# A change to a kernel

A Trainium2 kernel in raw Bass. Each change is traced through the code before it is run; then its result is given, and at the end why.

## The inputs

From the reference program:

~~~python
kernel_name = 'mk_seq_postln_d2_jaxref_r4_20e1a7'
~~~

The reference program's inputs, by name, type and shape:

~~~text
L0_attn_x: float32 [16, 512, 256]
L0_attn_conv_w: float32 [256, 4]
L0_attn_wq: float32 [256, 128]
L0_attn_wkg: float32 [256, 128]
L0_attn_wv: float32 [256, 256]
L0_attn_wg: float32 [256, 256]
L0_attn_bg: float32 [256]
L0_attn_wout: float32 [256, 256]
L0_attn_aug_balance: float32 [128]
L0_ffn_w_g: float32 [8, 256]
L0_ffn_c_fc: float32 [8, 256, 1024]
L0_ffn_c_proj: float32 [8, 1024, 256]
L1_attn_ln1_g: float32 [256]
L1_attn_ln1_b: float32 [256]
L1_attn_ln2_g: float32 [256]
L1_attn_ln2_b: float32 [256]
L1_attn_rms_in_w: float32 [256]
L1_attn_Wq: float32 [256, 256]
L1_attn_Wk: float32 [256, 256]
L1_attn_Wv: float32 [256, 512]
L1_attn_conv_q_w: float32 [256, 4]
L1_attn_conv_k_w: float32 [256, 4]
L1_attn_conv_v_w: float32 [512, 4]
L1_attn_Wa: float32 [256, 4]
L1_attn_dt_bias: float32 [4]
L1_attn_A_log: float32 [4]
L1_attn_Wb: float32 [256, 4]
L1_attn_Wg: float32 [256, 512]
L1_attn_o_norm_w: float32 [128]
L1_attn_Wo: float32 [512, 256]
L1_attn_W2: float32 [256, 256]
L1_attn_b2: float32 [256]
L1_ffn_fc1_A: float32 [64, 256, 64]
L1_ffn_fc1_B: float32 [64, 64, 1024]
L1_ffn_fc2_A: float32 [64, 1024, 64]
L1_ffn_fc2_B: float32 [64, 64, 256]
L1_ffn_fc1_logits: float32 [64]
L1_ffn_fc2_logits: float32 [64]
~~~

## The kernel

This version passes the check below. Parts that the changes do not touch are left out, as marked.

~~~python
from contextlib import ExitStack
import concourse.bass as bass
from concourse import mybir
F32 = mybir.dt.float32
I32 = mybir.dt.int32
U32 = mybir.dt.uint32
ALU = mybir.AluOpType
ACT = mybir.ActivationFunctionType
AX_X = mybir.AxisListType.X
P = 128
B, L, D = 16, 512, 256
NTOK = B * L
# ... lines 13 to 18 left out
MB = 256
NBLK = (NTOK * TOPK + EXPERTS * (MB - 1)) // MB
SLOTS = NBLK * MB
BLK = 512
# ... lines 23 to 51 left out
        ins = nc.vector.bn_stats(stats[:, t, :], z[:, t, :])
# ... lines 53 to 55 left out
        ins = nc.vector.bn_aggr(agg[:, t, :], stats[:, t, :])
# ... lines 57 to 60 left out
        ins = nc.vector.tensor_scalar(out[:, t, :], z[:, t, :], agg[:, t, 0:1], rstd[:, t:t + 1],
                                      ALU.subtract, ALU.mult)
# ... lines 63 to 71 left out
def route(nc, logits, slot_token, expert_of, get_at, weight, logits1, a1, b1, logits2, a2, b2, w1_out, w2_out):
# ... lines 73 to 76 left out
    with ExitStack() as ctx:
# ... lines 78 to 81 left out
        before = sb("before", [P, P])
# ... lines 83 to 126 left out
        with nc.Block() as block:
            @block.sync
            def _(sp):
# ... lines 130 to 134 left out
                def primitives(row, base, src_a, src_b, used, landed):
                    with sp.Fori(0, KT // DEEP) as t:
                        for u in range(DEEP):
                            for half in range(2):
                                k = sp.value_load(idx[row:row + 1, bass.ds(t * (2 * DEEP) + 2 * u + half, 1)], min_val=0, max_val=PRIM - 1)
                                rows = slice(half * RANK, (half + 1) * RANK)
                                if half == 0:
# ... lines 142 to 166 left out
            def _(act):
# ... lines 168 to 172 left out
                for n, landed, scaled, used in ((0, in1, scaled1, used1), (1, in2, scaled2, used2)):
# ... lines 174 to 178 left out
                    for m in range(4):
                        dst = w1s[:, m // 2, (m % 2) * 512:(m % 2) * 512 + 512] if n == 0 else \
                            w2s[:, 2 * m:2 * m + 2, :].rearrange("p a d -> p (a d)")
                        nc.scalar.copy(dst, acc[m][:]).then_inc(acc_out, 1)
            @block.tensor
            def _(pe):
                mm = nc.tensor.matmul
                def count(k):
                    pe.wait_ge(picked, k + 1)
                    pe.wait_ge(cst, 5)
                    flat = oh[k][:].rearrange("p t e -> p (t e)")
                    mm(p_before[k][:], before[:], flat, start=True, stop=True)
                    mm(p_total[k][:], ones[:, 0:P], flat, start=True, stop=True).then_inc(counted, 1)
# ... lines 192 to 213 left out
                for n, row in ((0, 0), (1, ROW2)):
                    for half in range(2):
                        ins = mm(acc[n][half * 64:half * 64 + 64, 0:KT], one[row:row + 1, :], ew[row:row + 1, half:SEL:2], start=True, stop=True)
# ... lines 217 to 223 left out
                for g in range(2 * NT // RING):
# ... lines 225 to 228 left out
                    elif g >= 7:
# ... lines 230 to 234 left out
            def _(dve):
# ... lines 236 to 270 left out
                flat = lambda x: x.rearrange("p e t -> p (e t)")
                dve.wait_ge(counted, 2)
                for k in range(2):
                    link(v.tensor_copy(total[k][:], p_total[k][:].rearrange("p (t e) -> p e t", e=EXPERTS)))
                    link(v.tensor_tensor_scan(flat(upto[:]), flat(nottile0[:]), flat(total[k][:]), 0.0, ALU.mult, ALU.add))
# ... lines 276 to 320 left out
def experts_mlp(nc, x_rows, slot_token, expert_of, w_in, w_out, out_rows):
    RT = MB // P
    J = FT // 2
    with ExitStack() as ctx:
        sb, ps, sem = opener(nc, ctx, "moe")
        two = lambda name, shape: [sb(f"{name}{i}", shape) for i in range(2)]
        ident = sb("ident", [P, P])
# ... lines 328 to 335 left out
        tp_ps = ps("tp", [P, DT, MB])
# ... lines 337 to 350 left out
        with nc.Block() as block:
# ... lines 352 to 368 left out
            def _(pool):
# ... lines 370 to 377 left out
                identity_tile(nc, pool, ident, id0, id1)
# ... lines 379 to 382 left out
                def step(n, u, h, one=True, second=True, third=True):
# ... lines 384 to 386 left out
                    dst = out_rows[bass.ds(n * MB, MB), :].rearrange("(t p) d -> p t d", p=P)
                    pool.wait_ge(o_ready, n + 1)
                    pool.dma_start(dst, osb[:]).then_inc(o_stored, 16)
# ... lines 390 to 394 left out
            def _(pe):
                def turn(n):
                    pe.wait_ge(x_in, n * (16 * RT) + 16 * RT)
                    for c in range(DT):
                        for t in range(RT):
                            ins = nc.tensor.transpose(tp_ps[:, c, t * P:(t + 1) * P], xin[t][:, c * P:(c + 1) * P], ident[:])
# ... lines 401 to 434 left out
            def _(act):
# ... lines 436 to 441 left out
                def turned(n):
                    act.wait_ge(x_turned, n + 1)
                    nc.scalar.copy(xT[:], tp_ps[:]).then_inc(xT_ready, 1)
# ... lines 445 to 469 left out
def mlp(nc, x_rows, w_in, w_out, out_rows, experts, blocks, gated_norm):
    RT = BLK // P
    with ExitStack() as ctx:
        sb, ps, sem = opener(nc, ctx, "ffn" if gated_norm else "moe")
        ident = sb("ident", [P, P])
# ... lines 475 to 482 left out
        tp_ps = [ps(f"tp{n}", [P, BLK]) for n in range(DT)]
# ... lines 484 to 502 left out
        with nc.Block() as block:
# ... lines 504 to 528 left out
            def _(pool):
                identity_tile(nc, pool, ident, id0, id1)
# ... lines 531 to 534 left out
                with pool.Fori(0, n_blocks) as n:
                    dst = out_rows[bass.ds(n * BLK, BLK), :].rearrange("(t p) d -> p t d", p=P)
# ... lines 537 to 544 left out
                    pool.dma_start(dst, osb[:]).then_inc(o_stored, 16)
# ... lines 546 to 548 left out
            def _(pe):
                def turn(n):
                    pe.wait_ge(x_in, n * 16 + 16)
                    pe.wait_ge(xT_ready, 2 * n + 1)
                    for c in range(DT):
                        for t in range(RT):
                            ins = nc.tensor.transpose(tp_ps[c][:, t * P:(t + 1) * P], xin[:, t, c * P:(c + 1) * P], ident[:])
# ... lines 556 to 586 left out
            def _(act):
                act.nop().then_inc(o_ready, 2)
                act.wait_ge(x_turned, 1)
                for c in range(DT):
                    nc.scalar.copy(xT[:, c, :], tp_ps[c][:]).then_inc(xT_ready, 1)
                with act.Fori(0, n_blocks) as n:
# ... lines 593 to 603 left out
                    for c in range(DT):
                        nc.scalar.copy(xT[:, c, :], tp_ps[c][:]).then_inc(xT_ready, 1)
# ... lines 606 to 632 left out
def linear_attention(nc, x_rows, xT_rows, conv_w, wq, wkg, wv, wg, bg, wout, aug_bal, w_gate, x1_rows, logits_out):
    with ExitStack() as ctx:
        sb, ps, sem = opener(nc, ctx, "gla")
        two = lambda name, shape: [sb(f"{name}{i}", shape) for i in range(2)]
        ident = sb("ident", [P, P])
# ... lines 638 to 688 left out
            def wait(name, n):
                assert 1 <= n <= per[name], name
                eng.wait_ge(s[name], b * per[name] + n)
            def done(name, n, ins):
                ins.then_inc(s[name], 1)
                wait(name, n)
            return wait, done
        flat = lambda x: x.rearrange("p a b -> p (a b)")
# ... lines 697 to 707 left out
        with nc.Block() as block:
            @block.sync
            def _(sp):
                for tile, src in ((cw, conv_w.rearrange("(t p) k -> p t k", p=P)), (wq_s, wq.rearrange("(t p) n -> p t n", p=P)),
                                  (wkg_s, wkg.rearrange("(t p) n -> p t n", p=P)), (wout_s, wout.rearrange("(t p) n -> p t n", p=P)),
                                  (wgate_s, w_gate.rearrange("(t p) n -> p t n", p=P))):
                    sp.dma_start(tile[:], src).then_inc(w_in, 16)
# ... lines 715 to 718 left out
                def load_x(b, u):
                    src = xT_rows[bass.ds(b * D, D), :].rearrange("(t p) l -> p t l", p=P)
                    sp.dma_start(xp[u][:, :, 3:3 + L], src).then_inc(x_in[u], 16)
                def load_res(b):
                    src = x_rows[bass.ds(b * L, L), :].rearrange("(t p) d -> p t d", p=P)
                    sp.dma_start(xres[:], src).then_inc(xres_in, 16)
# ... lines 725 to 742 left out
            def _(pool):
                cst = Chain(pool, pool_step)
                identity_tile(nc, pool, ident, id0, id1)
# ... lines 746 to 755 left out
                for half in range(2):
                    part = causal[rows(half), :].rearrange("p (h i) -> p h i", h=GH)
# ... lines 758 to 764 left out
                with pool.Fori(0, B) as b:
                    wait, _ = waiter(pool, b)
                    dst = x1_rows[bass.ds(b * L, L), :].rearrange("(t p) d -> p t d", p=P)
# ... lines 768 to 776 left out
                    pool.dma_start(dst, x1[:]).then_inc(x1_stored, 16)
# ... lines 778 to 785 left out
            def _(dve):
# ... lines 787 to 793 left out
                setup(v.memset(flat(Ab[:]), 0.0))
# ... lines 795 to 811 left out
                def gates(b):
# ... lines 813 to 816 left out
                    Chain(dve, gate_step, b)(v.tensor_tensor_scan(flat(G[:]), flat(notstart[:]), g[:], 0.0, ALU.mult, ALU.add))
# ... lines 818 to 828 left out
                def products(part, b, u):
                    wait, done = waiter(dve, b)
                    if part == 0:
                        wait("q", 1)
                        wait("E", 1)
                        done("qt", 1, tt(qt[:], flat(eR[:]), qs[:], ALU.mult))
                        wait("E", 2)
                        done("qhat", 1, tt(qhat[u][:], flat(eG[:]), qs[:], ALU.mult))
# ... lines 837 to 839 left out
                        done("aw", 1, tt(aw[:], qs[:], flat(k_[:]), ALU.mult))
# ... lines 841 to 852 left out
                def masked(t, b, u):
# ... lines 854 to 861 left out
                    elif t < TT - 1:
                        done("kvr", t + 1, tt(flat(kvm[:]), pKV[:], flat(blockmask[:]), ALU.mult))
# ... lines 864 to 874 left out
                def head_norm(part, b, u):
# ... lines 876 to 881 left out
                    elif part == 1:
# ... lines 883 to 886 left out
                    elif part == 2:
# ... lines 888 to 893 left out
                def tail(part, b):
                    wait, done = waiter(dve, b)
                    if part == 0:
                        dve.wait_ge(xres_in, b * 16 + 16)
                        for h in range(2):
                            wait("y", h + 1)
                            done("z", h + 1, tt(flat(z[:, 2 * h:2 * h + 2, :]), (pV, pW)[h][:], flat(xres[:, 2 * h:2 * h + 2, :]), ALU.add))
                        row_spread(nc, Chain(dve, tail_step, b * 2), z, stats, agg, var, TT, s["lnvar"], hold)
                    elif part == 1:
# ... lines 903 to 964 left out
            def _(act):
                a_op, copy = nc.scalar.activation, nc.scalar.copy
                def silu(b, u):
# ... lines 968 to 971 left out
                    done("xc", 1, a_op(flat(xc[:]), flat(yc[:]), ACT.Silu))
# ... lines 973 to 979 left out
                def squares(b, u):
                    wait, done = waiter(act, b)
                    wait("om", 1)
                    done("sq", 1, a_op(flat(sq[:]), flat(o[u][:]), ACT.Square))
                def exponents(part, b, u):
                    wait, done = waiter(act, b)
                    if part == 0:
                        wait("gg", 1)
                        done("ek", 1, a_op(ab[:], g[:], ACT.Exp))
                        done("k", 1, a_op(flat(k_[:]), ab[:], ACT.Copy, scale=-1.0, bias=1.0))
                        wait("D", 1)
                        done("E", 1, a_op(flat(eR[:]), flat(eR[:]), ACT.Exp))
                        done("E", 2, a_op(flat(eG[:]), flat(G[:]), ACT.Exp))
                        wait("D", 2)
                        done("E", 3, a_op(flat(khat[:]), flat(khat[:]), ACT.Exp))
# ... lines 995 to 1006 left out
                def values(t, b, u):
                    wait, done = waiter(act, b)
                    wait("vg", t + 1)
                    done("v", t + 1, copy(vg[u][:, t, :], (pV, pW)[t % 2][:]))
                def keys(b, u):
                    wait, done = waiter(act, b)
                    wait("kdp", 1)
                    for c in range(2):
                        done("kd", c + 1, copy(kd[u][rows(c), :, c, :], pA[rows(c), :].rearrange("p (t k) -> p t k", t=TT)))
                def turned(b, ps_name, name, dst):
                    wait, done = waiter(act, b)
                    wait(ps_name, 1)
                    for c in range(DT):
                        done(name, c + 1, copy(dst[:, c, :], (pA, pB)[c][:]))
# ... lines 1021 to 1024 left out
                def own(b, u):
                    wait, done = waiter(act, b)
                    wait("av", 1)
                    done("sig", 1, a_op(flat(sig[u][:]), flat(sig[u][:]), ACT.Tanh, scale=0.5))
# ... lines 1029 to 1063 left out
            def _(pe):
                mm, tp = nc.tensor.matmul, nc.tensor.transpose
# ... lines 1066 to 1082 left out
                def values(t, b):
# ... lines 1084 to 1086 left out
                    elif later(b, 1):
# ... lines 1088 to 1092 left out
                def scores(t, b, u):
# ... lines 1094 to 1099 left out
                    elif later(b, 0):
# ... lines 1101 to 1116 left out
                def outputs(t, b, u):
# ... lines 1118 to 1123 left out
                    elif later(b, 0):
# ... lines 1125 to 1134 left out
                def turn(src, name):
                    for c in range(DT):
                        for t in range(TT):
                            ins = tp((pA, pB)[c][:, t * P:(t + 1) * P], src[:, t, c * P:(c + 1) * P], ident[:])
                    mark(name, ins)
                def keys(b):
# ... lines 1141 to 1145 left out
                    for t in range(TT):
                        ins = tp(pA[:, t * P:(t + 1) * P], khat[:, 2 * t:2 * t + 2, :].rearrange("p c l -> p (c l)"), ident[:])
# ... lines 1148 to 1157 left out
                def tail(part, b, free):
# ... lines 1159 to 1169 left out
                    elif part == 1:
# ... lines 1171 to 1180 left out
                    elif part == 2:
# ... lines 1182 to 1231 left out
DH, KD, VD = 4, 64, 128
# ... lines 1233 to 1239 left out
def delta_rule(nc, x1_rows, slots_out, get_at, weight, ln1_g, ln1_b, rms_w, wq, wk, wv, conv_q, conv_k, conv_v, wa, dt_bias, a_log, wb, wg,
               o_norm, wo, ln2_g, ln2_b, w2, b2, x2_rows, hT_rows, blocks_out, blocks_in, x3_rows):
    with ExitStack() as ctx:
# ... lines 1243 to 1248 left out
        ident = sb("ident", [P, P])
# ... lines 1250 to 1266 left out
        got = [[sb(f"got{u}_{k}", [P, D]) for k in range(TOPK)] for u in range(TT)]
        ix = [sb(f"ix{u}", [P, TOPK], U32) for u in range(TT)]
        fz, xn, x2 = sb("fz", [P, TT, D]), sb("xn", [P, TT, D]), sb("x2", [P, TT, D])
        scr = sb("scr", [P, HV])
        sq = sb("sq", [P, TT, 2 * HK])
        ss = sb("ss", [P, TT])
        hT, hTg, h2T = sb("hT", [P, DT, L]), sb("hTg", [P, DT, L]), sb("h2T", [P, DT, L])
        y = sb("y", [P, 4, L])
        qk = sb("qk", [P, TT, 2, DH, KD])
        kb = sb("kb", [P, TT, DH, KD])
        kc = sb("kc", [P, 2, DH, KD])
        vn = sb("vn", [P, TT, DH, VD])
        v0, v1 = sb("v0", [P, 2, DH, VD]), two("v1_", [P, 2, DH, VD])
        gt = sb("gt", [P, TT, HV])
        XT0, XT1 = sb("XT0", [P, 6, 2 * P]), two("XT1_", [P, 6, 2 * P])
        t1, zr, z2, bt, sp_, a_, am = (sb(n, [P, TT, DH]) for n in ("t1", "zr", "z2", "bt", "sp", "a", "am"))
        ssq = sb("ssq", [P, 32])
        DT_, QD, U = ([sb(f"{n}{i}", [P, DH, P]) for i in range(k)] for n, k in (("DT", 2), ("QD", TT), ("U", TT)))
        Y = [sb(f"Y{i}", [P, DH, HP]) for i in range(2)]
        gam, gbn = two("gam", [P, 2, TT, DH]), two("gbn", [P, TT, DH])
        kd = sb("kd", [P, TT, DH, KD])
        R, QSe, dl = sb("R", [P, DH, VD]), sb("QSe", [P, DH, VD]), sb("dl", [P, DH, VD])
        S = sb("S", [P, H2, 2, VD])
        ov = sb("ov", [P, G])
        orr = sb("orr", [P, G])
        n1, xa, x3 = (sb(n, [P, TT, D]) for n in ("n1", "xa", "x3"))
        stats, agg, var, rstd = ([sb(f"{n}{i}", [P, TT] + w) for i in range(2)]
                                 for n, w in (("stats", [6]), ("agg", [2]), ("var", []), ("rstd", [])))
        o = sb("o", [P, TT, HV])
        bank = [ps(f"bank{n}", [P, 512]) for n in range(8)]
# ... lines 1297 to 1302 stand in the diff
                   gp=TT, gt=TT, aB=TT, DT=TT, kk=TT, na=TT, qd=TT, kd=TT, gs=1, gx=1, gb=1, rst=TT,
                   z=INV, T=MERGED, ut=INV, U=INV, y=INV, Ye=INV, Uf=TT, vmade=2, S=TT + 1, ks=TT, R=TT, qse=TT, dl=TT, de=TT, su=TT,
                   op=TT, o=TT, osq=TT, ov=1, orr=1, og=DH, oT=DH, oTe=DH, en=2, xe=2, tl_var=2, tl_rstd=2, n2=1, xa=1, n2T=2,
                   h2T=2, y2=2, yb=2, ge=1, x3=1)
        s = {n: sem("s_" + n) for n in per}
        w_in, aprep = sem("w_in"), sem("aprep")
        x1_in, got_in, got_used, ix_ready, gather = (sem(n) for n in "x1_in got_in got_used ix_ready gather".split())
        xn_stored, hT_stored, x2_in, hTg_in, x3_stored = (sem(n) for n in "xn_stored hT_stored x2_in hTg_in x3_stored".split())
        n_out, w_blk, v_out, t_in, base_step = (sem(n) for n in "n_out w_blk v_out t_in base_step".split())
        mix_step, ln_step, aff_step, cv_step, l2_step, soft_step, qk_step, gate_step, tail_step, last_step, res_step = (
            sem(n + "_step") for n in "mix ln aff cv l2 soft qk gate tail last res".split())
        id0, id1, cst, ready = sem("id0"), sem("id1"), sem("cst"), sem("ready")
        def waiter(eng, b):
            def wait(name, n):
                assert 1 <= n <= per[name], name
                eng.wait_ge(s[name], b * per[name] + n)
            def done(name, n, ins):
                ins.then_inc(s[name], 1)
                wait(name, n)
            return wait, done
        flat = lambda x: x.rearrange("p a b -> p (a b)")
        heads = lambda x: x.rearrange("p (h n) -> p h n", h=DH)
        later = lambda b, n: not isinstance(b, int) or b > n
        tokens = lambda t: slice(t * P, (t + 1) * P)
        half_tokens = lambda t: slice((t % 2) * P, (t % 2 + 1) * P)
        x_of = lambda t, u: XT0 if t < 2 else XT1[u]
        rows_of = lambda lv: slice(0, P) if lv < LEVELS - 1 else slice(HP, P)
        v_of = lambda t, u: (v0 if t < 2 else v1[u])[:, t % 2, :, :]
        def starts(period):
            period(-2, 0, ln=True)
            period(-1, 1, front=True, ln=True)
            period(0, 0, here=True, front=True, ln=True)
            period(1, 1, here=True, front=True, ln=True, past=True)
        def ends(period):
            period(B - 2, 0, here=True, front=True, past=True, end=True)
# ... lines 1338 to 1340 left out
        def loop(eng, period):
            starts(period)
            with eng.Fori(0, (B - 4) // 2) as i:
                for u in range(2):
                    period(i * 2 + 2 + u, u, here=True, front=True, ln=True, past=True, end=True)
            ends(period)
        with nc.Block() as block:
            @block.sync
            def _(sp):
# ... lines 1350 to 1354 left out
                for dst, src in ((wqkv[:, :, 0:HK], chan(wq)), (wqkv[:, :, HK:2 * HK], chan(wk)), (wqkv[:, :, 2 * HK:], chan(wv)),
# ... lines 1356 to 1359 left out
                    sp.dma_start(dst, src).then_inc(w_in, 16)
                with nc.allow_non_contiguous_dma(reason="a few hundred channel scales"):
                    for dst, src in ((rw[:], col(rms_w)), (g2[:], col(ln2_g)), (bb2[:], col(ln2_b)), (onw[:], col(o_norm))):
                        sp.dma_start(dst, src).then_inc(w_in, 16)
# ... lines 1364 to 1383 left out
                def period(b, u, here=False, front=False, ln=False, past=False, end=False):
                    if ln and later(b, -2):
                        src = by_row(x1_rows, b + 2)
                        sp.wait_ge(s["hT_ps"], b + 2)
                        sp.dma_start(fz[:], src).then_inc(x1_in, 16)
                    if here:
                        send_blocks(0, b)
                    if here:
                        return_blocks(0, b)
                        src = by_part(hT_rows, b)
# ... lines 1394 to 1396 left out
                        sp.dma_start(hTg[:], src).then_inc(hTg_in, 16)
                    if ln:
                        dst = by_row(x2_rows, b + 2)
                        sp.wait_ge(s["xn"], b + 3)
                        sp.dma_start(dst, xn[:]).then_inc(xn_stored, 16)
                    if here:
                        send_blocks(1, b)
                    if end:
                        dst = by_row(x3_rows, b - 2)
                        sp.wait_ge(s["x3"], b - 1)
                        sp.dma_start(dst, x3[:]).then_inc(x3_stored, 16)
                    if here:
                        return_blocks(1, b)
                        src = by_row(x2_rows, b)
# ... lines 1411 to 1413 left out
                        sp.dma_start(x2[:], src).then_inc(x2_in, 16)
                    if ln:
                        dst = by_part(hT_rows, b + 2)
                        sp.wait_ge(s["hT"], b * 2 + 6)
                        sp.dma_start(dst, hT[:]).then_inc(hT_stored, 16)
# ... lines 1419 to 1421 left out
            def _(pool):
# ... lines 1423 to 1435 left out
                identity_tile(nc, pool, ident, id0, id1)
                pool.wait_ge(id1, 1)
                def constants():
# ... lines 1439 to 1444 left out
                    for lv in range(BASE, LEVELS - 1):
                        half, blocks = 1 << lv, P // (2 << lv)
                        m = level[:, lv - BASE, :].rearrange("p (m n) -> p m n", n=half)
                        link(nc.gpsimd.affine_select(out=m, in_=m, compare_op=ALU.is_ge, fill=0.0, base=-half,
                                                     pattern=[[-2 * half, blocks], [0, half]], channel_multiplier=1))
                        link(nc.gpsimd.affine_select(out=m, in_=m, compare_op=ALU.is_gt, fill=0.0, base=2 * half,
                                                     pattern=[[2 * half, blocks], [0, half]], channel_multiplier=-1))
# ... lines 1452 to 1458 left out
                    nc.gpsimd.tensor_copy(id4[:], ident[:].unsqueeze(1).broadcast_to([P, DH, P])).then_inc(ready, 1)
                def power(b, src, out, gate, gate_n, name, width):
                    wait, _ = waiter(pool, b)
                    wait(gate, gate_n)
                    nc.gpsimd.tensor_tensor(out, src, mhalf[:, 0:width], ALU.pow).then_inc(s[name], 1)
# ... lines 1464 to 1477 left out
                def period(b, u, here=False, front=False, ln=False, past=False, end=False):
# ... lines 1479 to 1490 left out
                    if front:
# ... lines 1492 to 1504 left out
            def _(dve):
                v = nc.vector
                tt, stt, ts = v.tensor_tensor, v.scalar_tensor_tensor, v.tensor_scalar
                def weights_ready():
# ... lines 1509 to 1512 left out
                    wo_link(ts(flat(wo_s[:]), flat(wo_s[:]), onw[:, 0:1], None, ALU.mult))
# ... lines 1514 to 1558 left out
                def conv(n, b):
# ... lines 1560 to 1562 left out
                    for d in range(1, 4):
                        ins = stt(y[:, n % 4, d:L], bank[FRONT[n % 2]][:, 0:L - d], cw[:, n, 3 - d:4 - d], y[:, n % 4, d:L], ALU.mult, ALU.add)
# ... lines 1565 to 1580 left out
                def rates(part, b):
                    wait, done = waiter(dve, b)
                    link = Chain(dve, soft_step, b * 13)
                    if part == 0:
                        wait("ab_ps", 1)
                        ab = bank[FRONT[0]][:, 0:TT * 2 * DH].rearrange("p (t n) -> p t n", t=TT)
# ... lines 1587 to 1613 left out
                def values_beta(half, b, u):
                    wait, done = waiter(dve, b)
                    wait("te", NP_)
                    two = slice(2 * half, 2 * half + 2)
                    done("vb", half + 1, tt((v0, v1[u])[half][:], vn[:, two, :, :], bt[:, two, :].unsqueeze(3).broadcast_to([P, 2, DH, VD]), ALU.mult))
                def scan(pair, b):
                    wait, done = waiter(dve, b)
                    for t in (2 * pair, 2 * pair + 1):
# ... lines 1622 to 1625 left out
                        elif later(b, 0):
                            dve.wait_ge(s["kd"], (b - 1) * TT + t + 3)
                        done("DT", t + 1, v.tensor_tensor_scan(flat(DT_[i][:]), bank[CHUNK[i]][:], flat(id4[:]), 0.0, ALU.mult, ALU.add))
# ... lines 1629 to 1641 left out
                def merge(lv, t, b):
                    wait, done = waiter(dve, b)
                    i, half = t % 2, 1 << lv
# ... lines 1645 to 1650 left out
                    first = T[:, i, :, :].rearrange("p h (m k n) -> p h m k n", k=2, n=half)[:, :, :, 0, :]
                    mask = level[:, lv - BASE, :].rearrange("p (m n) -> p m n", n=half).unsqueeze(1)
                    done("T", turn_of(t, lv - BASE, LEVELS - 1 - BASE), v.copy_predicated(first, mask.broadcast_to([P, DH, HP // half, half]),
                                                               z.rearrange("p h (m n) -> p h m n", n=half)))
# ... lines 1655 to 1657 left out
                def chunk(t, part, b, u):
# ... lines 1659 to 1664 left out
                    elif part == 2:
# ... lines 1666 to 1672 left out
                def gated(half, b):
                    wait, done = waiter(dve, b)
                    link = Chain(dve, gate_step, b * 2)
                    link.n = half
                    wait("osq", 2 * half + 2)
                    wait("gt", 2 * half + 2)
                    two = slice(2 * half, 2 * half + 2)
# ... lines 1680 to 1684 left out
                def residual(p, b):
# ... lines 1686 to 1689 left out
                    done("xe", p + 1, tt(flat(xa[:, 2 * p:2 * p + 2, :]), bank[MIX[p]][:], flat(x2[:, 2 * p:2 * p + 2, :]), ALU.add))
# ... lines 1691 to 1697 left out
                def bias(p, b):
# ... lines 1699 to 1702 left out
                    done("yb", p + 1, tt(x3[:, 2 * p:2 * p + 2, :], bank[SIDE][:].rearrange("p (t d) -> p t d", t=2),
# ... lines 1704 to 1714 left out
                def period(b, u, here=False, front=False, ln=False, past=False, end=False):
# ... lines 1716 to 1718 left out
                    for slot in range(2 * (LEVELS + 1)):
# ... lines 1720 to 1727 left out
                        if front and 1 <= slot <= NP_:
# ... lines 1729 to 1731 left out
                        if slot == 15:
                            if front:
# ... lines 1734 to 1758 left out
                        if slot == 7 and front:
                            lengths(b + 1)
                        if slot == 9 and front:
                            rates(0, b + 1)
                            unit(b + 1)
                        if slot == 10 and front:
# ... lines 1765 to 1774 left out
                        if slot == 13 and front:
# ... lines 1776 to 1779 left out
                        if slot == 14 and front:
# ... lines 1781 to 1787 left out
            def _(act):
                a_op, copy = nc.scalar.activation, nc.scalar.copy
# ... lines 1790 to 1798 left out
                def turned(b):
# ... lines 1800 to 1803 left out
                    for c in range(DT):
                        done("hT", c + 1, a_op(hT[:, c, :], bank[FRONT[c]][:], ACT.Copy, scale=rw[:, c:c + 1]))
                def tap(n, b):
                    wait, done = waiter(act, b)
                    wait("pj", n + 1)
                    done("tap", n + 1, a_op(y[:, n % 4, :], bank[FRONT[n % 2]][:], ACT.Copy, scale=cw[:, n, 3:4]))
                def conv_silu(n, b):
                    wait, done = waiter(act, b)
                    wait("cv", n + 1)
                    done("si", n + 1, a_op(y[:, n % 4, :], y[:, n % 4, :], ACT.Silu))
                def spread_out(n, b):
                    wait, done = waiter(act, b)
                    wait("tk", n + 1)
                    src = bank[FRONT[n % 2]][:].rearrange("p (t c) -> p t c", t=TT)
                    if n < 4:
                        dst = qk[:, :, n // 2, 2 * (n % 2):2 * (n % 2) + 2, :].rearrange("p t h d -> p t (h d)")
                    else:
                        dst = vn[:, :, n - 4, :]
                    done("te", n + 1, copy(dst, src))
                def rates(part, b, u):
                    wait, done = waiter(act, b)
                    if part == 0:
                        wait("ab", 1)
                        done("beta", 1, a_op(bt[:], bt[:], ACT.Sigmoid))
                        done("abs", 1, a_op(sp_[:], t1[:], ACT.Abs))
                        done("abs", 2, a_op(sp_[:], sp_[:], ACT.Exp, scale=-1.0))
                    else:
                        wait("g_in", 1)
                        done("a", 1, a_op(a_[:], sp_[:], ACT.Exp))
                        wait("gs", 1)
                        done("gx", 1, a_op(gam[u][:].rearrange("p a t h -> p (a t h)"), bank[FRONT[1]][:, 0:2 * G], ACT.Exp))
                def channels(half, b, u):
                    wait, done = waiter(act, b)
                    dst = (XT0, XT1[u])[half]
# ... lines 1838 to 1844 stand in the diff
                    wait("DT", t + 1)
                    for h in range(DH):
                        ins = a_op(kd[:, t, h, :], k_of[:, h, :], ACT.Copy, scale=DT_[t % 2][:, h, P - 1:P])
                    done("kd", t + 1, ins)
                def squares_qk(b):
                    _, done = waiter(act, b)
                    done("qsq", 1, a_op(sq[:].rearrange("p t n -> p (t n)"), qk[:].rearrange("p t a h d -> p (t a h d)"), ACT.Square))
                def unit_o(h, b):
                    wait, done = waiter(act, b)
                    act.wait_ge(gate_step, b * 2 + 2)
                    wait("orr", 1)
                    for t in range(TT):
                        part = o[:, t, h * VD:(h + 1) * VD]
                        ins = a_op(part, part, ACT.Copy, scale=orr[:, t * DH + h:t * DH + h + 1])
                    done("og", h + 1, ins)
                def keep_keys(b):
                    _, done = waiter(act, b)
                    done("kc", 1, copy(kc[:], qk[:, 2:4, 1, :, :]))
                def gate(t, b):
                    wait, done = waiter(act, b)
                    wait("gp", t + 1)
                    done("gt", t + 1, a_op(gt[:, t, :], bank[SIDE][:], ACT.Silu))
                def squares(t, b):
                    wait, done = waiter(act, b)
                    wait("o", t + 1)
                    for h in range(DH):
                        ins = a_op(scr[:, h * VD:(h + 1) * VD], o[:, t, h * VD:(h + 1) * VD], ACT.Square,
                                   accum_out=ov[:, t * DH + h:t * DH + h + 1])
                    done("osq", t + 1, ins)
                def chunk(t, part, b, u):
# ... lines 1875 to 1880 left out
                    elif part == 1:
                        wait("dl", t + 1)
                        done("de", t + 1, copy(dl[:], heads(bank[CHUNK[0]][:])))
# ... lines 1884 to 1887 left out
                def half_level(lv, t, b):
# ... lines 1889 to 1891 left out
                    done("U", n, copy(U[t][:], heads(bank[UT][:])))
                    wait("y", n)
                    done("Ye", n, copy(Y[i][rows_of(lv), :, :], bank[YZ[i]][rows_of(lv), 0:DH * HP].rearrange("p (h c) -> p h c", h=DH)))
                def turned_o(c, b):
                    wait, done = waiter(act, b)
                    wait("oT", c + 1)
                    done("oTe", c + 1, copy(y[:, c, :], bank[TURN_O[c]][:]))
                def turned_n(c, b):
                    wait, done = waiter(act, b)
                    wait("n2T", c + 1)
                    done("h2T", c + 1, a_op(h2T[:, c, :], bank[SIDE][:], ACT.Identity, scale=g2[:, c:c + 1], bias=bb2[:, c:c + 1]))
                def gelu(b):
                    wait, done = waiter(act, b)
                    wait("yb", 2)
                    done("ge", 1, a_op(flat(x3[:]), flat(x3[:]), ACT.Gelu))
                def period(b, u, here=False, front=False, ln=False, past=False, end=False):
# ... lines 1908 to 1910 left out
                    for slot in range(2 * (LEVELS + 1)):
# ... lines 1912 to 1928 left out
                        if front and 2 <= slot <= NP_ + 1:
# ... lines 1930 to 1937 left out
                        if front and 1 <= slot <= NP_:
# ... lines 1939 to 1943 left out
                        if front and slot == 6:
# ... lines 1945 to 1947 left out
                        if front and slot < NP_:
# ... lines 1949 to 1955 left out
                        if front and slot == 9:
# ... lines 1957 to 1962 left out
                        if front and slot == 11:
                            rates(1, b + 1, w)
                        if front and slot == 12:
                            channels(0, b + 1, w)
                        if front and slot == 13:
                            channels(1, b + 1, w)
# ... lines 1969 to 1977 left out
            def _(pe):
                pe.wait_ge(w_in, 16 * 20)
                pe.wait_ge(id1, 1)
                mm, tp = nc.tensor.matmul, nc.tensor.transpose
                def mark(name, ins):
                    ins.then_inc(s[name], 1)
                def turn_h(b):
                    wait, _ = waiter(pe, b)
                    wait("h", 1)
                    for c in range(DT):
                        for t in range(TT):
                            ins = tp(bank[FRONT[c]][:, tokens(t)], fz[:, t, c * P:(c + 1) * P], ident[:])
                    mark("hT_ps", ins)
                def project(n, b):
                    wait, _ = waiter(pe, b)
                    wait("hT", 2) if n < 2 else wait("te", n - 1)
                    for c in range(DT):
                        ins = mm(bank[FRONT[n % 2]][:], wqkv[:, c, n * P:(n + 1) * P], hT[:, c, :], start=(c == 0), stop=(c == DT - 1))
                    mark("pj", ins)
                def to_tokens(n, b):
                    wait, _ = waiter(pe, b)
                    wait("si", n + 1)
                    for t in range(TT):
                        ins = tp(bank[FRONT[n % 2]][:, tokens(t)], y[:, n % 4, tokens(t)], ident[:])
                    mark("tk", ins)
                def rates(b):
                    wait, _ = waiter(pe, b)
                    wait("te", NP_ - 1)
                    for t in range(TT):
                        for c in range(DT):
# ... lines 2008 to 2014 stand in the diff
                        wait("qn", 1)
# ... lines 2016 to 2030 stand in the diff
                    if t == 0:
                        pe.wait_ge(hTg_in, b * 16 + 16)
                    else:
                        wait("gt", t)
                    for c in range(DT):
                        ins = mm(bank[SIDE][:], hTg[:, c, tokens(t)], wg_s[:, c, :], start=(c == 0), stop=(c == DT - 1))
                    mark("gp", ins)
                def chunk(t, part, b, u):
                    wait, _ = waiter(pe, b)
                    X, at = x_of(t, u), half_tokens(t)
                    if part == 0:
                        wait("S", t + 1)
                        for n in range(H2):
                            mm(bank[CHUNK[0]][:, 2 * n * VD:2 * (n + 1) * VD], X[:, 2 + n, at], flat(S[:, n, :, :]), start=True, stop=True)
                        if t > 0:
                            wait("o", t)
                        for n in range(H2):
                            ins = mm(bank[CHUNK[1]][:, 2 * n * VD:2 * (n + 1) * VD], X[:, n, at], flat(S[:, n, :, :]), start=True, stop=True)
                        mark("ks", ins)
                    elif part == 1:
                        wait("Uf", t + 1)
                        wait("R", t + 1)
                        for h in range(DH):
                            ins = mm(bank[CHUNK[0]][:, h * VD:(h + 1) * VD], U[t][:, h, :], R[:, h, :], start=True, stop=True)
                        mark("dl", ins)
                    else:
                        wait("kd", t + 1)
                        wait("de", t + 1)
                        for h in range(DH):
                            r = slice((h % 2) * KD, (h % 2 + 1) * KD)
# ... lines 2061 to 2066 left out
                def spread_rates(pair, b):
                    wait, _ = waiter(pe, b)
                    wait("am", 1)
                    for t in (2 * pair, 2 * pair + 1):
                        for h in range(DH):
                            ins = mm(bank[CHUNK[t % 2]][:, h * P:(h + 1) * P], am[:, t, h:h + 1].broadcast_to([P, P]), ident[:],
                                     start=True, stop=True)
                        mark("aB", ins)
                def reach(b):
# ... lines 2076 to 2079 left out
                    mm(bank[FRONT[1]][:, 0:G], upto[:], rates_in, start=True, stop=True)
                    mark("gs", mm(bank[FRONT[1]][:, G:2 * G], ones[:], rates_in, start=True, stop=True))
                def key_products(pair, b, u):
                    wait, _ = waiter(pe, b)
                    wait("qkT", 3 * pair + 3)
                    for t in (2 * pair, 2 * pair + 1):
                        X, at = x_of(t, u), half_tokens(t)
                        if pair:
                            wait("Uf", t - 1)
                        for h in range(DH):
                            r, n, dst = slice((h % 2) * KD, (h % 2 + 1) * KD), h // 2, bank[KKB[t % 2][h % 2]]
                            mm(dst[:, n * P:(n + 1) * P], X[r, 2 + n, at], X[r, 4 + n, at], start=True, stop=True)
                            ins = mm(dst[:, (2 + n) * P:(3 + n) * P], X[r, 2 + n, at], X[r, n, at], start=True, stop=True)
                        mark("kk", ins)
                def first_half(lv, t, b):
                    wait, _ = waiter(pe, b)
                    i, half = t % 2, 1 << lv
# ... lines 2097 to 2103 left out
                    for h in range(DH):
                        ins = tp(bank[UT][:, h * P:(h + 1) * P], T[:, i, h, :], ident[:])
                    mark("ut", ins)
                    for h in range(DH):
                        first = T[:, i, h, :].rearrange("p (m k n) -> p m k n", k=2, n=half)[:, :, 0, :]
                        ins = mm(bank[YZ[i]][rows_of(lv), h * HP:(h + 1) * HP].rearrange("p (m n) -> p m n", n=half),
# ... lines 2110 to 2123 left out
                def turn_o(c, b):
                    wait, _ = waiter(pe, b)
                    wait("og", c + 1)
                    for t in range(TT):
                        ins = tp(bank[TURN_O[c]][:, tokens(t)], o[:, t, c * P:(c + 1) * P], ident[:])
                    mark("oT", ins)
                def mix_out(p, b):
                    wait, _ = waiter(pe, b)
                    wait("oTe", DH)
                    for t in (2 * p, 2 * p + 1):
                        for c in range(DH):
                            ins = mm(bank[MIX[p]][:, (t % 2) * D:(t % 2 + 1) * D], y[:, c, tokens(t)], wo_s[:, c, :],
                                     start=(c == 0), stop=(c == DH - 1))
                    mark("en", ins)
                def turn_n(c, b):
                    wait, _ = waiter(pe, b)
                    wait("h2T", c) if c else wait("n2", 1)
                    for t in range(TT):
                        ins = tp(bank[SIDE][:, tokens(t)], n1[:, t, c * P:(c + 1) * P], ident[:])
                    mark("n2T", ins)
                def dense(p, b):
                    wait, _ = waiter(pe, b)
                    wait("yb", 1) if p else wait("h2T", 2)
                    for t in (2 * p, 2 * p + 1):
                        for c in range(DT):
                            ins = mm(bank[SIDE][:, (t % 2) * D:(t % 2 + 1) * D], h2T[:, c, tokens(t)], w2_s[:, c, :],
                                     start=(c == 0), stop=(c == DT - 1))
                    mark("y2", ins)
                def period(b, u, here=False, front=False, ln=False, past=False, end=False):
                    w = 1 - u
                    if isinstance(b, int) and b == -1:
                        pe.wait_ge(ready, 1)
# ... lines 2156 to 2163 stand in the diff
                            first_half(lv, 2 * pair, b)
                        t, part = CHUNK_AT.get(slot, (None, None))
                        if t is not None and t >= 2 and past:
                            if slot == 0 and here:
                                pe.wait_ge(s["DT"], b * TT + 2)
                            chunk(t, part, b - 1, w)
                        if t is not None and t < 2 and here:
                            if slot == 9:
                                pe.wait_ge(s["DT"], b * TT + TT)
                            chunk(t, part, b, u)
                        if here and lv < 0:
                            if slot == 0 and past:
                                pe.wait_ge(s["Uf"], b * TT)
                            if slot == 0 and end:
                                pe.wait_ge(s["yb"], (b - 1) * 2)
                            key_products(pair, b, u)
                        if slot == 7 and here:
                            if past:
                                pe.wait_ge(s["o"], b * TT)
                            spread_rates(1, b)
                        if slot == 15 and front:
                            if here:
# ... lines 2186 to 2196 stand in the diff
                            if here:
                                pe.wait_ge(s["qd"], b * TT + TT)
                            for c in range(DH - 1):
                                turn_o(c, b - 1)
                        if front and 2 <= slot <= NP_ + 1:
                            to_tokens(slot - 2, b + 1)
                        if here and lv >= BASE:
                            second_half(lv, 2 * pair, b)
                            second_half(lv, 2 * pair + 1, b)
                        if past and 1 <= slot <= TT:
                            if slot == 1 and here:
                                pe.wait_ge(s["qd"], b * TT + 2)
                            elif slot == 1 and end:
                                pe.wait_ge(s["yb"], (b - 1) * 2)
                            gate(slot - 1, b - 1)
                        if front and slot < NP_:
                            project(slot, b + 1)
                        if past and slot == 9:
                            turn_o(DH - 1, b - 1)
                        if front and slot == 11:
                            reach(b + 1)
# ... lines 2218 to 2224 stand in the diff
                            if front:
                                pe.wait_ge(s["qkT"], (b + 2) * 6)
                            turn_h(b + 2)
                        if past and slot == 15:
                            dense(1, b - 1)
                loop(pe, period)
INPUTS = dict(
    L0_attn_x=(B, L, D), L0_attn_conv_w=(D, 4), L0_attn_wq=(D, DK_ALL), L0_attn_wkg=(D, DK_ALL), L0_attn_wv=(D, D),
    L0_attn_wg=(D, D), L0_attn_bg=(D,), L0_attn_wout=(D, D), L0_attn_aug_balance=(DK_ALL,),
    L0_ffn_w_g=(EXPERTS, D), L0_ffn_c_fc=(EXPERTS, D, FF), L0_ffn_c_proj=(EXPERTS, FF, D),
    L1_attn_ln1_g=(D,), L1_attn_ln1_b=(D,), L1_attn_ln2_g=(D,), L1_attn_ln2_b=(D,), L1_attn_rms_in_w=(D,),
    L1_attn_Wq=(D, DH * KD), L1_attn_Wk=(D, DH * KD), L1_attn_Wv=(D, DH * VD), L1_attn_conv_q_w=(DH * KD, 4),
    L1_attn_conv_k_w=(DH * KD, 4), L1_attn_conv_v_w=(DH * VD, 4), L1_attn_Wa=(D, DH), L1_attn_dt_bias=(DH,),
    L1_attn_A_log=(DH,), L1_attn_Wb=(D, DH), L1_attn_Wg=(D, DH * VD), L1_attn_o_norm_w=(VD,), L1_attn_Wo=(DH * VD, D),
    L1_attn_W2=(D, D), L1_attn_b2=(D,),
    L1_ffn_fc1_A=(PRIM, D, RANK), L1_ffn_fc1_B=(PRIM, RANK, FF), L1_ffn_fc2_A=(PRIM, FF, RANK),
    L1_ffn_fc2_B=(PRIM, RANK, D), L1_ffn_fc1_logits=(PRIM,), L1_ffn_fc2_logits=(PRIM,))
def build_program(nc, a, out_rows):
    scratch = lambda name, rows, cols: nc.dram_tensor(name, (rows, cols), F32).ap()
    x1_rows, x3_wide = scratch("token_rows", NTOK, D), scratch("mixed_rows", NTOK + BLK, D)
    x3_rows = x3_wide[0:NTOK, :]
    logits = scratch("router_logits", NTOK, EXPERTS)
    x2_rows, hT_rows = scratch("normed_rows", NTOK, D), scratch("channel_rows", B * P, DT * L)
    blocks = (2 * DH, P // SUB_, SUB_, SUB_)
    blocks_out, blocks_in = (nc.dram_tensor(name, blocks, F32).ap() for name in ("blocks_out", "blocks_in"))
    slots_out = scratch("slots_out", SLOTS, D)
    w1, w2 = scratch("ffn_w1", D, FF), scratch("ffn_w2", FF, D)
    linear_attention(nc, a["x_rows"], a["xT_rows"], *[a["L0_attn_" + n] for n in
                     ("conv_w", "wq", "wkg", "wv", "wg", "bg", "wout", "aug_balance")], a["w_gate"], x1_rows, logits)
    with ExitStack() as ctx:
# ... lines 2255 to 2264 left out
def kernel(**inputs):
# ... lines 2266 to 2282 left out
    out_rows = nc.dram_tensor("out_rows", (NTOK, D), F32, kind="ExternalOutput").ap()
# ... lines 2284 to 2286 left out
~~~

## The check

Each version is built for the chip and then run in the instruction-level simulator with its race detector on. The run must end, and the outputs must be finite and agree with the reference within bounds. A version can fail by a data race, a semaphore race, a deadlock, NaN or inf, wrong values, a read of memory that it has not written, or a refusal by the build. The simulator fills memory that was never written with NaN and refuses most reads of bytes that still belong to an earlier tile.

## Change 1, to the kernel above

~~~diff
--- before.py
+++ after.py
@@ -1297,6 +1297,7 @@
         UT, YZ, SIDE, CHUNK, FRONT = 0, (1, 2), 3, (4, 5), (6, 7)
         TURN_O, MIX = (UT, YZ[0], YZ[1], SIDE), (SIDE, UT)
         KKB = ((UT, YZ[0]), (YZ[1], SIDE))
+        TURN_K = (*FRONT, SIDE)
         INV, MERGED = TT * (LEVELS - BASE), TT * (LEVELS - 1 - BASE)
         per = dict(ln_var=2, ln_rstd=2, xn=1, u=1, qsq=1, ss=1, ssv=1, ssr=1, h=1, hT_ps=1, hT=2, pj=NP_, tap=NP_, cv=NP_, si=NP_, tk=NP_,
                    te=NP_, ab_ps=1, ab=1, beta=1, abs=2, g_in=1, a=1, am=1, l2v=1, l2r=1, qn=1, kb=1, kc=1, vb=2, bk=6, qkT=6,
@@ -1838,7 +1839,7 @@
                     for m in range(3):
                         n = 3 * half + m
                         wait("bk", n + 1)
-                        done("qkT", n + 1, copy(dst[:, 2 * m:2 * m + 2, :], bank[FRONT[n % 2]][:].rearrange("p (a c) -> p a c", a=2)))
+                        done("qkT", n + 1, copy(dst[:, 2 * m:2 * m + 2, :], bank[TURN_K[m]][:].rearrange("p (a c) -> p a c", a=2)))
                 def decay_keys(t, b):
                     wait, done = waiter(act, b)
                     k_of = qk[:, t, 1, :, :] if t < 2 else kc[:, t - 2, :, :]
@@ -2008,7 +2009,7 @@
                             ins = mm(bank[FRONT[0]][:, t * 2 * DH:(t + 1) * 2 * DH], hT[:, c, tokens(t)], wab[:, c, :],
                                      start=(c == 0), stop=(c == DT - 1))
                     mark("ab_ps", ins)
-                def channels(half, b):
+                def channels(half, b, past):
                     wait, _ = waiter(pe, b)
                     if half == 0:
                         wait("te", NP_)
@@ -2016,15 +2017,18 @@
                         wait("kb", 1)
                     for m in range(3):
                         use = 3 * half + m
-                        if use >= 2:
-                            wait("qkT", use - 1)
+                        if use >= 3:
+                            wait("qkT", use - 2)
+                        elif use == 2:
+                            if past:
+                                pe.wait_ge(s["xe"], b * 2 - 3)
                         elif use == 1:
                             wait("gx", 1)
                         for n in (2 * m, 2 * m + 1):
                             for t in (2 * half, 2 * half + 1):
                                 src = (kb[:, t, :, :] if n >= 4 else qk[:, t, n // 2, :, :])[:, 2 * (n % 2):2 * (n % 2) + 2, :]
                                 at = (n % 2) * 2 * P + (t % 2) * P
-                                ins = tp(bank[FRONT[use % 2]][:, at:at + P], flat(src), ident[:])
+                                ins = tp(bank[TURN_K[m]][:, at:at + P], flat(src), ident[:])
                         mark("bk", ins)
                 def gate(t, b):
                     wait, _ = waiter(pe, b)
@@ -2156,8 +2160,6 @@
                         pe.wait_ge(aprep, 3)
                     for slot in range(2 * (LEVELS + 1)):
                         pair, lv = slot // (LEVELS + 1), slot % (LEVELS + 1) - 1
-                        if past and slot == 10:
-                            mix_out(0, b - 1)
                         if here and lv >= BASE:
                             if slot == 13 and past:
                                 pe.wait_ge(s["xe"], b * 2)
@@ -2186,11 +2188,15 @@
                                 pe.wait_ge(s["o"], b * TT + 2)
                             spread_rates(0, b + 1)
                         if past and slot == 14:
+                            if front:
+                                pe.wait_ge(s["qkT"], (b + 2) * 6)
                             turn_n(0, b - 1)
                         if past and slot == 15:
                             dense(0, b - 1)
                         if here and lv >= BASE:
                             first_half(lv, 2 * pair + 1, b)
+                        if past and slot == 10:
+                            mix_out(0, b - 1)
                         if front and slot == 9:
                             rates(b + 1)
                         if past and slot == 9:
@@ -2218,7 +2224,7 @@
                         if past and slot == 11:
                             mix_out(1, b - 1)
                         if front and slot in (12, 13):
-                            channels(slot - 12, b + 1)
+                            channels(slot - 12, b + 1, past)
                         if past and slot == 14:
                             turn_n(1, b - 1)
                         if ln and slot == 15:
~~~

### Trace

1. Hunks in order.
 - `TURN_K = (*FRONT, SIDE)` gives banks (6, 7, 3).
 - ACT `channels` reads `bank[TURN_K[m]]` instead of `bank[FRONT[n % 2]]`.
 - PE `channels` gains `past`; the `qkT` wait becomes `use - 2` from use 3, and use 2 waits on `xe` only if `past`.
 - The PE transposes go to `bank[TURN_K[m]]`.
 - `mix_out(0, b - 1)` at slot 10 moves from the head of the slot to behind the second `first_half`.
 - `turn_n(0, b - 1)` at slot 14 gains a `qkT` wait when `front`.
 - The call passes `past`.

2. Do writer and reader name the same bank? PE use 3*half+m writes `TURN_K[m]`; ACT n = 3*half+m reads `TURN_K[m]` after `wait("bk", n + 1)`. Uses 0 to 5 land in banks 6, 7, 3, 6, 7, 3 on both sides. Columns: `at` is (n % 2)*256 + (t % 2)*128, at most 384, plus 128 gives 512 fp32, one full bank. ACT copies `[P, 2, 256]` out of it. PE writes PSUM and ACT reads it, both legal. Names and shapes agree.

3. Reuse inside one batch. Use 3 waits `qkT` 1 (use 0 copied out), use 4 waits 2, use 5 waits 3. Each is exactly the previous tenant of that bank. For batch 5 the absolute values are 31, 32, 33. Use 2 no longer waits on `qkT` 1, but it no longer writes bank 6. Use 0 takes bank 6 after `te` NP_ and `qn` 1; use 1 takes bank 7 after `gx` 1, the ACT read of bank 7. Those two waits are unchanged in target and purpose.

4. Use 2 on SIDE (bank 3) with `past`. Call argument is b+1, so `b * 2 - 3` is 2(b+1)-3 = 2b-1. `xe` has two per batch, so batch b-1, p=0 is (b-1)*2+1 = 2b-1. Trips: period 1 waits 1; period 6 waits 11; period 14 (B-2) waits 27. That increment is `done("xe", p + 1, tt(... bank[MIX[p]][:] ...))` with `MIX[0] = SIDE`. Earlier SIDE tenants in the period: pair 0's key products at slot 0, gates at slots 1 to 4, pair 1's key products at slot 8, `turn_o(3)` at slot 9, then `mix_out(0)`. The latter waits `oTe` DH, the copy of `turn_o(3)`; `turn_o(3)` came behind the `qd` wait of b*TT+TT. So `xe` is the last reader.

5. Does waiting on `xe` at slot 12 close a cycle? PE must have issued `mix_out(0)` (slot 10) by then, and it has. At slot 13 PE already waits `xe` >= 2b before its first `first_half`, hence both residuals had to finish from PE work up to slot 12. The remaining possibility is that DVE's `residual(0)` sits behind something that needs the end of `channels(0)`. Later uses belong to slot 13. DVE's placement of `residual` is left out; nothing printed joins it to `qkT` or `bk`. No cycle in the printed lines.

6. Use 2 without `past`. Periods -1 and 0 have `front` and no `past`.
 - In period -1, batch 0's use 2 is the first use of SIDE.
 - In period 0, `key_products(0,0)` and `key_products(1,0)` wrote SIDE as `KKB[1][1]` for t=1 and t=3, and nothing in use 2 names their readers. Is the t=3 read ordered before slot 12? Use 1, issued just before, waits `gx` of batch 1. `gx` needs `gs` from `reach(1)` at slot 11, and on ACT it follows `g_in`, made by DVE rates for b+1, whose part 0 stands at DVE slot 9. Use 0 also waits `qn`.
 - VectorE is strict FIFO per the Trainium skill's TensorE page, but the same skill's VectorE page says program order alone does not make a dependent read safe. Here the edge needed is that a DVE read of bank 3 finished before a later DVE op signalled. Those later signals come through the DVE, ACT, PE and ACT again, and the DVE chains wait on their own increments through `done`.
 - The lines with the `na` and `qd` reads and their slot are left out. In periods with `past`, PE waits for all four `qd` at slot 9, so DVE reaches the t=3 `qd` without any PE work of slot 10 or later. `reach` at slot 11 and `g_in` come later. The printed code points to an order through `done("qd")` and the subsequent DVE queue; it cannot be shown completely.

7. Use 5 on SIDE at slot 13. Between slots 12 and 13 PE writes no other SIDE data: `mix_out(1)` goes to `MIX[1] = UT`, `turn_n` starts at slot 14, and `dense` at 15. Closed by `wait("qkT", 3)`.

8. Who writes SIDE after use 5?
 - With `past` and `front`: `turn_n(0)` at slot 14, now behind `(b + 2) * 6`, which is batch b+1's sixth `qkT`: (b+1)*6+6. Period 1 waits 18, period 14 waits 96. `turn_n(1)` waits `h2T` 1 and follows.
 - Without `past`, period -1: the next writer is `key_products(0, 0)`, whose own wait is only `qkT` 3. Is ACT still copying use 5? Slot 15 with `ln` and `front` runs `pe.wait_ge(s["qkT"], (b + 2) * 6)` = 6 before `turn_h`, on the same PE queue. Period 0 has it too, with 12.
 - Period B-2 has no `ln`, but it has `past`, so step 8's first guard applies.
 Every front period has a guard.

9. The new guard at slot 14 against a cycle. ACT reaches `channels(1, b + 1, w)` in its slot 13; that needs `bk` 6, already issued by PE. ACT's half levels in slot 13 read what PE issued in slot 13. `turned_n` needs `n2T`, so if ACT did it before `channels(1)` there would be a cycle; `turn_n` is slot 14 on PE, and its ACT counterpart cannot usefully stand before slot 14. Its line is left out. The same total was awaited at slot 15 before.

10. The moved `mix_out(0)`. It now comes after the slot-10 `chunk` and the `first_half` calls. Slot 10 gives lv = 1; the `xe` wait at slot 13 protects UT before `first_half`, and `mix_out(1)` uses UT at slot 11, which fits levels starting at 4, so no `first_half` runs in slot 10. `spread_rates` and `turn_n` are at other slots. Could a slot-10 `chunk` wait on DVE or ACT work lying behind `residual(0)`, which waits `en`? `CHUNK_AT` and DVE's residual slot are left out. `residual(0)` on DVE ahead of the `R` that slot 10's PE chunk needs would be a hang; nothing printed shows that order. On banks the move is harmless: its input wait `oTe` and its output bank are unchanged, and `mix_out(1)` still follows at slot 11.

11. Accumulation bits in bank 3. The transposes clear and overwrite as whole groups; the `mix_out(0)` groups have stopped and been read before use 2, and `turn_n` and `dense` start anew. No open group is crossed.

12. Weighing. All `qkT` and `xe` numbers match their tenants, and each following SIDE writer has a guard. Open points are DVE's residual position against the moved `mix_out(0)` (a possible hang), and period 0's unguarded use 2 (a possible race). Neither is shown by printed lines. The riskiest new access is the use 2 transpose into bank 3, closed by `pe.wait_ge(s["xe"], b * 2 - 3)` with `past` and by the `gx` and `qn` waits in period 0. The forecast is that the version passes.

Verdict before the run: it passes the check (chance of passing: 77 in 100).

### Result

The version passed the check. It also gave the right result on a Trainium2 chip.

## Why change 1 passed

A near version deadlocked:

~~~text
DeadlockException: Deadlock detected!
simulate(): machine quiescent with 17 timeline(s) still parked — deadlock:
  Core 0: DVE waits for PE, PE waits for DVE.
  The program has branches, so an instruction said to be still to come may never run.
  Core 0: DVE is stuck at I-9420 (Memset, kernel.py:1651): gdr_s_z (Sem144) is 18 and must be >= 19. PE I-14615 (Matmult, kernel.py:2124) would add 1, but comes 31 instructions after I-14578, where PE is stuck; 53 more instructions would add to it.
  Core 0: PE is stuck at I-14578 (Matmult, kernel.py:2031): gdr_s_xe (Sem168) 
~~~

From that version to this one:

~~~diff
--- before.py
+++ after.py
@@ -2022,5 +2022,5 @@
                         elif use == 2:
                             if past:
-                                pe.wait_ge(s["xe"], b * 2 - 1)
+                                pe.wait_ge(s["xe"], b * 2 - 3)
                         elif use == 1:
                             wait("gx", 1)
~~~

The riskiest access is use 2 of `channels`. It transposes into SIDE, the bank that `mix_out(0, b - 1)` has just filled and `residual` reads. The line that keeps it right is `pe.wait_ge(s["xe"], b * 2 - 3)`. The call passes the period plus one, so in period p it asks for 2p - 1: the first of the two `xe` counts of batch p - 1, whose matmul PE issued at slot 10. The residual can therefore finish, and its read of SIDE is over.

The near version asked for `b * 2 - 1`, which is 2p + 1. In period 1 that is 3. This count comes from batch 1, whose `mix_out` PE issues only in period 2, behind the wait. The message shows PE stuck at a Matmult on the line of these transposes, on `gdr_s_xe`; its values are cut off. DVE, stuck at a Memset, needs `gdr_s_z` 19 from PE I-14615, which comes after the stuck I-14578. That is a cycle.

Reuse among the six uses is closed by `wait("qkT", use - 2)`. The slot-14 wait on `(b + 2) * 6` holds `turn_n` back until use 5 is copied out. The deciding rule comes from the code's counts, and the message confirms it.

The trace in hindsight. The forecast was right. Step 4 decided it: it recounted `xe` as 1, 11 and 27 for periods 1, 6 and 14, and the recount agrees. Step 9 has one false remark: "The same total was awaited at slot 15 before". That wait stands under `if ln and slot == 15`, and period 14 has no `ln`, so there the wait for 96 is new.

Steps 5, 9 and 10 rested partly on DVE and ACT placements that are left out, and step 10 also took the first merge level as 4. The pass settles their hang doubts for this program. Step 6 left the order in period 0 open. The race detector reported nothing there, and the chip gave the right result, but neither proves that order for every timing on the chip.

To carry over. When a software-pipelined kernel moves a transpose into a bank used by another stage, recompute the semaphore target with the caller's batch shift. Check that it names the bank's last reader and that its producer is issued before the wait.
